# A change to a kernel

A Trainium2 kernel in raw Bass. Each change is traced through the code before it is run; then its result is given, and at the end why.

## The inputs

From the reference program:

~~~python
kernel_name = 'mk_vit_tower_d1_tok_img256_r4_299e37'
~~~

The reference program's inputs, by name, type and shape:

~~~text
x: float32 [64, 64, 64, 1]
L0_tok_p_w: float32 [3, 32]
L0_tok_p_b: float32 [32]
L0_tok_fw1: float32 [4, 32, 32, 12, 12, 2]
L0_tok_fw2: float32 [4, 32, 32, 12, 12, 2]
L0_tok_w_w: float32 [4, 32, 32]
L0_tok_w_b: float32 [4, 32]
L0_tok_bn_g: float32 [4, 32]
L0_tok_bn_b: float32 [4, 32]
L0_tok_q_w: float32 [32, 1]
L0_tok_q_b: float32 [1]
L0_attn_W_qkv: float32 [64, 192]
L0_attn_b_qkv: float32 [192]
L0_attn_W_out: float32 [64, 64]
L0_attn_b_out: float32 [64]
L0_ffn_Wg: float32 [8, 64]
L0_ffn_bg: float32 [8]
L0_ffn_W1: float32 [8, 256, 64]
L0_ffn_b1: float32 [8, 256]
L0_ffn_W2: float32 [8, 64, 256]
L0_ffn_b2: float32 [8, 64]
~~~

## The kernel

This version passes the check below. Parts that the changes do not touch are left out, as marked.

~~~python
from contextlib import ExitStack
import numpy as np
# ... lines 3 to 8 stand in the diff
P = 128
BANKS = 8
B, S, C = 64, 64, 32
LAYERS, M = 4, 12
KX = 2 * M
XQ, XR = 4, 16
BQ, B2 = 4, 2
CH = BQ * B2
CHUNKS = B // CH
COLS = CH * XR * S
QUART = COLS // 4
PAIRS = CHUNKS // 2
XB = 3 * B
STAGE = 3 * BQ * 144
STAGED = CHUNKS - 1
PIECE = 12
KYG = M // 4
E, H, D = 8, 256, 64
# ... lines 27 to 32 left out
def forward_jobs(c, first=False, last=False):
    over_y = [("dfty", c + 1, j) for j in range(8)]
    if first:
# ... lines 36 to 43 left out
def inverse_jobs(c, first=False, last=False):
    back = [("back", c + 1, bq, ri) for bq in range(BQ) for ri in range(2)]
    idft = [("idftx", c + 1, j) for j in range(8)]
    if first:
# ... lines 48 to 68 left out
FWD_FIRST = forward_jobs(0, first=True)
FWD_PAIR = forward_jobs(0) + forward_jobs(1)
FWD_LAST = forward_jobs(0) + forward_jobs(1, last=True)
MIX = [("mix", j) for j in range(KYG * KX // 3)]
INV_FIRST = inverse_jobs(0, first=True)
INV_PAIR = inverse_jobs(0) + inverse_jobs(1)
INV_LAST = inverse_jobs(0) + inverse_jobs(1, last=True)
for seg in (FIELD, FWD_FIRST, FWD_PAIR, FWD_LAST, MIX, INV_FIRST, INV_PAIR, INV_LAST):
    assert len(seg) % BANKS == 0
# ... lines 78 to 87 left out
for j in range(8):
    TAIL += [("xnT", j)] + ([("qkv", 2 * j - 2), ("qkv", 2 * j - 1)] if j else [])
TAIL += [("qkv", 14), ("qkv", 15), ("knorm", 0)] + [("kv", j) for j in range(8)] + [("qT", 0), ("qT", 1)]
for j in range(8):
    TAIL += [("attnT", j)] + ([("qT", j + 2)] if j < 6 else []) + ([("proj", (j - 3) // 2)] if j in (3, 5) else [])
TAIL += [("proj", 2), ("proj", 3)] + [("x2T", j) for j in range(5)] + [("gate", 0)]
TAIL += [("x2T", j) for j in range(5, 8)] + [("gate", 1)] + [("combT", j) for j in range(4)]
TAIL_ACT = ("xnT", "qkv", "qT", "attnT", "x2T", "combT")
def tail_no(kind, j):
    return TAIL.index((kind, j))
# ... lines 98 to 104 stand in the diff
        def sb(name, cols, parts=P):
            return ctx.enter_context(nc.sbuf_tensor(name, [parts, cols], F32))
        def sem(name):
            return ctx.enter_context(nc.semaphore(name))
        bank = [ctx.enter_context(nc.psum_tensor(f"bank{i}", [P, 512], F32)) for i in range(BANKS)]
# ... lines 110 to 115 stand in the diff
        area_pt = sb("area_pt", 2 * 4096)
        area_p, area_t = area_pt[:, 0:4096], area_pt[:, 4096:8192]
        area_s = sb("area_s", 2 * STAGE)
        fy = sb("fy", 2 * 2 * M)
        gx = sb("gx", 2 * 96)
        fyt = sb("fyt", 2 * P)
        gxf = sb("gxf", 2 * 96)
# ... lines 123 to 125 left out
        ident = sb("ident", P)
# ... lines 127 to 129 left out
        pw = sb("pw", 4 * P + KYG * P)
# ... lines 131 to 138 left out
        xs = area_x
        os_ = area_o
        stage = [area_s[:, 0:STAGE], area_s[:, STAGE:2 * STAGE]]
        fy_out = [area_s[:, 0:96 * C], area_o[:, COLS:COLS + 96 * C]]
        turned = area_t
        v_fwd = area_v
        v_t = [area_o[:, 0:COLS], area_pt[:, :]]
        v_inv = [area_v[:, :], area_x[:, 0:COLS]]
        pix_inv = [area_p, area_x[:, COLS:COLS + 4096]]
        W = PIECE * 2 * P
        w_slot = [area_v[:, 0:W], area_v[:, W:2 * W], area_p[:, 0:W], area_s[:, 0:W]]
        W_PLAN = [0, 1, 3, 2, 3, 2]
        fpix = area_o[:, 0:2048]
        fpos = area_o[:, 2048:2432]
        f_y = [area_o[:, COLS + 384 * k:COLS + 384 * (k + 1)] for k in range(2)]
        f_x = [area_o[:, COLS + 768 + 384 * k:COLS + 768 + 384 * (k + 1)] for k in range(2)]
        READ_ORDER = [CHUNKS - 2, CHUNKS - 1] + list(range(CHUNKS - 2))
        v_last = [[a[:, QUART * q:QUART * (q + 1)] for q in range(4)] for a in (area_v, area_x, area_o)]
        READ_BUF = [0, 1, 2, 3, 0, 1, 2, 1]
        v_last.append([area_o[:, COLS:COLS + QUART], area_o[:, COLS + QUART:COLS + 2 * QUART],
                       area_p[:, 0:QUART], area_p[:, QUART:2 * QUART]])
        hq = [area_t[:, 0:2048], area_x[:, COLS:COLS + 2048]]
        h = area_t[:, 2048:4096]
        vv = area_x[:, 0:2048]
        wk = area_x[:, 6144:12288]
        xnT = area_v[:, 0:4096]
        qT = area_v[:, 4096:8192]
# ... lines 166 to 174 stand in the diff
        wq_s = area_s[:, 0:192]
        wo_s = area_s[:, 192:256]
        wg_s = area_s[:, 256:264]
# ... lines 178 to 184 stand in the diff
        v_in = [[sem(f"v_in{p}{q}") for q in range(4)] for p in range(2)]
        v_out = [[sem(f"v_out{p}{q}") for q in range(4)] for p in range(2)]
        wc_in = sem("wc_in")
        w_in = [sem(f"w_in{k}") for k in range(4)]
        t_zero = sem("t_zero")
        wf_mm = sem("wf_mm")
# ... lines 191 to 206 left out
        tail_in = sem("tail_in")
# ... lines 208 to 214 left out
        rows_set = sem("rows_set")
        pe_tail = sem("pe_tail")
        act_tail = sem("act_tail")
        dve_tail = sem("dve_tail")
        s_step = sem("s_step")
        s_root = sem("s_root")
# ... lines 221 to 227 stand in the diff
        y_cp = sem("y_cp")
        y_turn = sem("y_turn")
        y_done = sem("y_done")
        out_done = sem("out_done")
        passed = {e: sem(f"passed_{e}") for e in ("pe", "dve", "pool", "sp")}
        def stop_for(eng, name, signal, value):
            eng.wait_ge(signal, value)
            eng.sem_inc(passed[name], 1)
        CONSTS = [(fy[:, :], c_fy), (gx[:, :], c_g), (fyt[:, :], c_fyt), (gxf[:, :], c_gf), (fyi[:, :], c_fyi), (ident[:, :], c_id), (avg[:, :], c_avg),
                  (ones[:, :], c_ones), (image[:, :], c_image), (gi[0:96, :], c_gi), (pw[:, 0:4 * P], p_t), (pw[0:48, 4 * P:], p_e),
                  (chan[:, 0:LAYERS], w_b), (chan[:, LAYERS:2 * LAYERS], bn_g), (chan[:, 2 * LAYERS:3 * LAYERS], bn_b),
                  (qbd[:, 0:32], q_bd), (qbd[:, 32:33], q_b)]
# ... lines 240 to 247 left out
        INV_IN = len(INV_FIRST) // 2
# ... lines 249 to 265 left out
        def _(sp):
            for dst, src in CONSTS:
                sp.dma_start(dst, src).then_inc(const_in, 16)
            sp.dma_start(wconv[:, :], w_bd[0]).then_inc(wc_in, 16)
            sp.dma_start(fpix, x_t).then_inc(fpix_in, 16)
            sp.dma_start(fpos, c_pos).then_inc(fpix_in, 16)
# ... lines 272 to 277 left out
            def weights(m, piece):
                k = W_PLAN[piece]
                src = spec_w[:, piece * W:(piece + 1) * W] if m is None else \
# ... lines 281 to 297 left out
            def mixing(m):
                base = at_mix(m)
# ... lines 300 to 314 left out
            def inverse(m):
                fetch = load_field if m is None else load
                base = at_mix(m)
# ... lines 318 to 332 left out
            with sp.Fori(0, LAYERS - 1) as m:
# ... lines 334 to 342 left out
                sp.dma_start(wconv[:, :], w_bd[bass.ds(m + 1, 1)].rearrange("a p n -> (a p) n")).then_inc(wc_in, 16)
# ... lines 344 to 376 left out
            for dst, src in ((wq_s, wqkv), (wo_s, wout), (wg_s, wgate), (b2_s, b2)):
                sp.dma_start(dst, src).then_inc(tail_in, 16)
# ... lines 379 to 383 left out
            for k in range(CHUNKS):
                if k < 3:
                    sp.wait_ge(read_mm, 4 * (k + 1))
                    load_last(k + 4)
                if k == 5:
                    sp.wait_ge(read_mm, 4 * 6)
                    load_last(7)
                read_out_store(sp, k)
                if k >= 1:
# ... lines 393 to 399 stand in the diff
                sp.dma_start(comb_dram.rearrange("e (i ab t) -> ab e i t", ab=2, t=512)[ab],
                             cT[ab * D:ab * D + E, :].rearrange("e (i t) -> e i t", t=512)).then_inc(comb_out, 16)
            sp.wait_ge(comb_out, 32)
# ... lines 403 to 409 stand in the diff
                if i >= 1:
                    final_store(sp, i - 1)
            final_store(sp, 3)
            sp.wait_ge(out_done, 16 * 4)
        @block.tensor
        def _(pe):
            pe.wait_ge(const_in, CONST_READY)
            pe.wait_ge(wc_in, 16)
            for q in range(4):
                mm = pe.matmul(bank[0][:, q * P:(q + 1) * P], pw[:, q * P:(q + 1) * P], wconv[:, :],
                               start=True, stop=True)
            mm.then_inc(wf_mm, 1)
# ... lines 422 to 426 left out
            def run(seg, half_base, m, i=0):
                for j, job in enumerate(seg):
                    pe.wait_ge((act_job, dve_job)[j % 2], half_base + (j // 2 + 1))
                    product(seg, half_base, m, i, j, job)
            def product(seg, half_base, m, i, j, job):
                kind = job[0]
                ps = bank[j % BANKS]
                if kind == "fdfty":
                    c = job[1]
                    if c == 0:
                        pe.wait_ge(fpix_in, 32)
                        for f in range(3):
                            pe.matmul(ps[:, 96 + f * 48:96 + (f + 1) * 48], fpos[:, f * P:(f + 1) * P], fy[:, 0:48],
                                      start=True, stop=True)
                    for hf in range(2):
                        mm = pe.matmul(ps[:, hf * 48:(hf + 1) * 48], fpix[:, (2 * c + hf) * P:(2 * c + hf + 1) * P],
                                       fy[:, 0:48], start=True, stop=True)
                elif kind == "fdftx":
                    c = job[1]
                    emptied(half_base, place(seg, "fdfty", c))
                    for hb2 in range(4):
                        for ri in range(2):
                            at = hb2 * 96 + ri * 48
                            mm = pe.matmul(ps[0:48, hb2 * 96:(hb2 + 1) * 96], f_y[c % 2][:, at:at + 48],
                                           gxf[:, ri * 96:(ri + 1) * 96], start=(ri == 0), stop=(ri == 1))
                elif kind == "lift":
# ... lines 453 to 455 left out
                    at = (2 * hf + b2_) * 96
                    for kyg in range(KYG):
                        mm = pe.matmul(ps[:, kyg * 96:(kyg + 1) * 96], pw[0:48, (4 + kyg) * P:(5 + kyg) * P],
                                       f_x[c % 2][0:48, at:at + 96], start=True, stop=True)
                elif kind == "dfty":
# ... lines 461 to 464 left out
                    for k in range(4):
                        for half in range(2):
                            mm = pe.matmul(ps[:, k * P:(k + 1) * P], src[:, :, half, 4 * n + k],
                                           fyt[:, half * P:(half + 1) * P], start=(half == 0), stop=(half == 1))
                elif kind == "dftx":
# ... lines 470 to 472 left out
                    for kyg in range(KYG):
                        for ri in range(2):
                            at = bq * 768 + ri * 384 + kyg * P
                            mm = pe.matmul(ps[:, kyg * 96:(kyg + 1) * 96], fy_out[c][:, at:at + P],
                                           gx[:, ri * 96:(ri + 1) * 96], start=(ri == 0), stop=(ri == 1))
                elif kind == "mix":
# ... lines 479 to 486 left out
                    for k in range(3):
                        g = 3 * n + k
                        for ri in range(2):
                            at = (g % PIECE * 2 + ri) * P
                            x_at = g * XB + (1 - ri) * B
                            mm = pe.matmul(ps[:, k * P:(k + 1) * P], w_slot[W_PLAN[n // 4]][:, at:at + P],
                                           xs[:, x_at:x_at + P], start=(ri == 0), stop=(ri == 1))
                elif kind == "back":
# ... lines 495 to 500 left out
                    for kyg in range(KYG):
                        at = kyg * 576 + bq * 144 + ri * 48
# ... lines 503 to 506 left out
                        mm = pe.transpose(ps[0:96, kyg * P:(kyg + 1) * P], src, ident[:, :])
                elif kind == "idftx":
# ... lines 509 to 512 left out
                    for k in range(4):
                        mm = pe.matmul(ps[:, k * P:(k + 1) * P], src[:, :, 4 * n + k], gi[0:96, :],
                                       start=True, stop=True)
                else:
# ... lines 517 to 523 left out
                    for k in range(2):
                        at = (XR * k + n) * P
                        pe.matmul(ps[:, :].rearrange("p (q b y) -> p q b y", q=BQ, b=B2)[:, :, k],
                                  pix_inv[c][:, at:at + P], fyi[:, :], start=(k == 0), stop=False)
                    at, w = n * 512, wconv[:, :]
                    if m is None:
                        at, w = 3 * QUART + n % 4 * 512, wfield[:, n // 4 * P:(n // 4 + 1) * P]
                    mm = pe.matmul(ps[:, :], w, v_inv[c][:, at:at + 512], start=False, stop=True)
                mm.then_inc(pe_job, 1)
            def inverse(m):
# ... lines 534 to 540 left out
                pe.matmul(bank[7][:, 0:1], avg[:, :], bnw[:, 0:1], start=True, stop=True).then_inc(bn_mm, 1)
                pe.wait_ge(bn_dev, layer(m) + 1)
                pe.matmul(bank[7][:, 8:9], avg[:, :], bnw[:, 2:3], start=True, stop=True).then_inc(bn_mm, 1)
# ... lines 544 to 554 left out
            pe.matmul(bank[7][:, 0:1], wfield[:, 0:P], qbd[:, 0:1], start=True, stop=True).then_inc(bn_mm, 1)
            pe.wait_ge(a_ready, 2)
            for c in range(CHUNKS):
                if c >= 2:
                    pe.wait_ge(fin_in[c - 2], 64)
                for g in range(4):
                    n = 4 * c + g
                    if n >= BANKS:
                        pe.wait_ge((read_act, read_dve)[n % 2], (n - BANKS) // 2 + 1)
                    for j in range(4):
                        mm = pe.matmul(bank[n % BANKS][32 * j:32 * j + 32, :], a32[:, :],
                                       v_last[READ_BUF[c]][g][:, j * 512:(j + 1) * 512], start=True, stop=True)
                    mm.then_inc(read_mm, 1)
            pe.wait_ge(read_act, 2 * CHUNKS)
            pe.wait_ge(read_dve, 2 * CHUNKS)
            def start_tail(kind, j):
                n = tail_no(kind, j)
                if n >= BANKS:
                    tail_wait(n - BANKS)
                return bank[n % BANKS]
            def tail_wait(n):
                a, d = tail_count(n)
                if a:
# ... lines 578 to 588 stand in the diff
                if kind in ("xnT", "qT", "x2T"):
                    if j % 4 == 0 and kind != "qT":
# ... lines 591 to 597 stand in the diff
                        pe.wait_ge(s_step, 1)
                        pe.wait_ge(rows_set, 1)
                    tail_wait(tail_no("xnT", j // 2))
                    for k in range(2):
                        t = 2 * j + k
                        mm = pe.matmul(ps[:, k * 192:(k + 1) * 192], xnT[:, t * P:(t + 1) * P], wq_s,
                                       start=True, stop=True)
                elif kind == "knorm":
                    pe.wait_ge(k_sq, 1)
                    for t in range(TILES):
                        mm = pe.matmul(ps[0:D, 2 * t:2 * t + 2], sq[:, t * D:(t + 1) * D], image[:, :],
                                       start=True, stop=True)
                elif kind == "kv":
                    for k in range(8):
                        t, b = 8 * (j % 4) + k, j // 4
                        mm = pe.matmul(ps[0:D, k * D:(k + 1) * D], k_v[64 * b:64 * b + 64, t, 1, :],
                                       vv[64 * b:64 * b + 64, t * D:(t + 1) * D], start=True, stop=True)
                elif kind == "attnT":
                    tail_wait(tail_no("qT", j))
                    if j == 0:
                        pe.wait_ge(rows_set, 2)
                    for k in range(8):
                        b = 8 * j + k
                        at = (32 * (b % 2) + b // 2) * D
                        pe.matmul(ps[0:D, k * D:(k + 1) * D], kvs[:, at:at + D], qT[:, b * D:(b + 1) * D],
                                  start=(k == 0), stop=False)
                    mm = pe.matmul(ps[0:D, :], wq_s[:, 128:192], xnT[:, j * 512:(j + 1) * 512],
                                   start=False, stop=True)
                elif kind == "proj":
                    tail_wait(tail_no("attnT", 2 * j + 1))
                    for k in range(8):
                        t = 8 * j + k
                        mm = pe.matmul(ps[:, k * D:(k + 1) * D], atT[:, t * P:(t + 1) * P], wo_s, start=True, stop=True)
                elif kind == "gate":
                    tail_wait(tail_no("x2T", 4 * j + 3))
                    for k in range(16):
                        t = 16 * j + k
                        mm = pe.matmul(ps[:, k * E:(k + 1) * E], xnT[:, t * P:(t + 1) * P], wg_s,
                                       start=True, stop=True)
                else:
                    if j == 0:
                        pe.wait_ge(s_step, 7)
                    for k in range(4):
                        mm = pe.transpose(ps[:, k * P:(k + 1) * P], xn[:, (4 * j + k) * P:(4 * j + k + 1) * P], ident[:, :])
                mm.then_inc(pe_tail, 1)
            pe.wait_ge(tail_in, 16 * 4)
# ... lines 644 to 661 stand in the diff
                for t in range(4):
# ... lines 663 to 677 stand in the diff
                                           hb[e % 2][:, ab * 1024 + half * 512:ab * 1024 + (half + 1) * 512],
# ... lines 679 to 685 stand in the diff
            turn_back(3)
        def unload(copy, neg, add_bias, j, job):
            kind = job[0]
            ps = bank[j % BANKS]
            if kind == "fdfty":
                if job[1] == 0:
                    for k in range(2):
                        for hf in range(2):
                            copy(f_y[k].rearrange("p (h m f) -> p h m f", h=2, f=4)[:, hf, :, 1:4],
                                 ps[:, 96:240].rearrange("p (f m) -> p m f", f=3))
                return copy(f_y[job[1] % 2].rearrange("p (m f) -> p m f", f=4)[:, :, 0], ps[:, 0:96])
            if kind == "fdftx":
                return copy(f_x[job[1] % 2][0:48, :], ps[0:48, 0:384])
            if kind == "dfty":
                _, c, n = job
                dst = fy_out[c % 2].rearrange("p (m c) -> p c m", c=C)
                return copy(dst[:, 4 * n:4 * n + 4, :], ps[:, :].rearrange("p (c m) -> p c m", c=4)[:, :, 0:96])
            if kind == "back":
                _, c, bq, ri = job
                at = bq * 1024 + ri * 384
                return copy(turned[0:96, at:at + 384], ps[0:96, 0:384])
            if kind == "idftx":
                _, c, n = job
                dst = pix_inv[c % 2].rearrange("p (m o) -> p o m", o=C)
                return copy(dst[:, 4 * n:4 * n + 4, :], ps[:, :].rearrange("p (o m) -> p o m", o=4))
            if kind == "mix":
                n = job[1]
                kyg, kx = 3 * n // KX, 3 * n % KX
                dst = os_[:, :].rearrange("p (g q m k) -> p g k m q", g=KYG, m=3 * B2, k=KX)[:, kyg, kx:kx + 3]
                src = ps[:, 0:384].rearrange("p (k m q) -> p k m q", k=3, m=2 * B2)
# ... lines 716 to 719 left out
            return add_bias(v_inv[c][:, n * 512:(n + 1) * 512], ps[:, :])
        def unload_spectra(copy, neg, j, job, chunk):
            src = bank[j % BANKS][:, 0:288].rearrange("p (k r q) -> p k r q", r=2, q=2)
            if job[0] == "lift":
                at = chunk * BQ + (job[3] * 32 + 2 * job[2])
                dst = xs[:, :].rearrange("p (k r b) -> p k r b", r=3, b=B)[:, :, :, at:at + 2]
            else:
                at = chunk * BQ + job[2]
                cols = slice(at, at + 1) if isinstance(at, int) else bass.ds(at, 1)
                dst = xs[:, :].rearrange("p (k r e b) -> p k r e b", r=3, e=B2, b=B // B2)[:, :, :, :, cols]\
# ... lines 730 to 733 left out
        def _(act):
            def copy(dst, src):
                return act.activation(dst, src, ACT.Copy)
            def neg(dst, src):
                return act.activation(dst, src, ACT.Copy, scale=-1.0)
# ... lines 739 to 751 left out
            def relu(at):
                act.activation(at, at, ACT.Relu, bias=sc[:, 1:2], scale=sc[:, 0:1]).then_inc(v_act, 1)
# ... lines 754 to 764 left out
            def inverse(m):
                first = (lambda q: lambda: relu_inverse(m, 0, 0, q))
                run(MIX, at_mix(m), 0, m is not None and {22: first(0)})
                run(INV_FIRST, at_inv(m), 0, m is not None and {4: first(1), 10: first(2), 14: first(3)})
                def extra(i, c):
                    if m is None:
                        return {}
                    base = 32 * c
                    return four(relu_inverse, [base + k for k in (6, 12, 18, 24)], m, i, c + 1)
# ... lines 774 to 779 left out
            act.sem_inc(act_job, 4)
            act.wait_ge(wf_mm, 1)
            act.activation(wfield[:, :], bank[0][:, :], ACT.Copy).then_inc(wf_cp, 1)
# ... lines 783 to 798 left out
            for c in range(CHUNKS):
                for g in (0, 2):
# ... lines 801 to 804 left out
                    act.activation(hq[c % 2][:, g * 512:(g + 1) * 512], bank[n % BANKS][:, :], ACT.Identity,
                                   bias=bnw[:, 12:13]).then_inc(read_act, 1)
# ... lines 807 to 809 left out
            def root_half(step, half):
                at = 16 * half
                root(step, small[:, 320 + at:336 + at], small[:, 288 + at:304 + at])
            root_half(1, 0)
            for n, (kind, j) in enumerate(TAIL):
                if kind in TAIL_ACT:
                    act.wait_ge(pe_tail, n + 1)
                    ps = bank[n % BANKS]
                    if kind == "qkv":
                        src = ps[:, 0:384].rearrange("p (t a c) -> p t a c", a=3, c=D)
                        act.activation(wk[:, 512 * (j // 2) + 256 * (j % 2):512 * (j // 2) + 256 * (j % 2) + 256]
                                       .rearrange("p (t a c) -> p t a c", a=2, c=D), src[:, :, 0:2], ACT.Square)
# ... lines 822 to 828 stand in the diff
                    root_half(2, 1)
                if (kind, j) == ("qkv", 15):
                    act.wait_ge(s_step, 3)
                    act.activation(sq.rearrange("p (t c) -> p t c", c=D),
                                   wk[:, 0:4096].rearrange("p (t a c) -> p t a c", a=2, c=D)[:, :, 1], ACT.Square)\
                       .then_inc(k_sq, 1)
                    root(3, small[:, 320:352], small[:, 288:320])
                    root(4, small[0:D, 448:512], small[0:D, 384:448])
                if (kind, j) == ("attnT", 7):
                    root_half(5, 0)
                if (kind, j) == ("x2T", 3):
                    root_half(6, 1)
                if (kind, j) == ("x2T", 7):
                    act.wait_ge(s_root, 7)
                    act.activation(small[:, 320:352], small[:, 288:320], ACT.Exp).then_inc(a_step, 1)
            act.sem_inc(hid_relu, 4)
            act.sem_inc(y_cp, 1)
            with act.Fori(0, 4) as i:
                for e in range(E):
# ... lines 848 to 855 stand in the diff
                act.activation(yT, bank[4][:, :], ACT.Copy).then_inc(y_cp, 1)
        @block.vector
        def _(dve):
            chained = [0]
            def link(ins):
                chained[0] += 1
                ins.then_inc(dve_chain, 1)
                dve.wait_ge(dve_chain, chained[0])
            def copy(dst, src):
                return dve.tensor_copy(dst, src)
            def neg(dst, src):
                return dve.tensor_scalar(dst, src, -1.0, None, ALU.mult)
            def add_bias(dst, src):
                return dve.tensor_scalar(dst, src, wb_now[:, 0:1], None, ALU.add)
            def stat(seg, half_base, m, i, c, n):
# ... lines 871 to 875 left out
                at = i * 192 + (c * 96 + n * 6)
                cols = slice(at, at + 6) if isinstance(at, int) else bass.ds(at, 6)
                dve.bn_stats(stats[:, cols], v_inv[c][:, n * 512:(n + 1) * 512]).then_inc(stat_done, 1)
            def turn(m, i, c, q):
                stop_for(dve, "dve", v_act, m * V_ACT + i * 8 + (4 * c + q + 1))
                at = slice(q * QUART, (q + 1) * QUART)
                dve.transpose(v_t[c % 2][:, at], v_fwd[:, at]).then_inc(v_tp, 1)
            def run(seg, half_base, m=None, i=0, turns={}):
                for j, job in enumerate(seg):
# ... lines 885 to 898 left out
            def batch_norm(m, wait_at):
# ... lines 900 to 905 left out
                def column(k):
                    return chan[:, k:k + 1] if m is None else chan[:, bass.ds(m + (k + 1), 1)]
                stop_for(dve, "dve", stat_done, n * (16 * CHUNKS) + 16 * CHUNKS)
                step(dve.bn_aggr(bnw[:, 0:2], stats[:, :]))
                dve.sem_inc(bn_agg, 1)
# ... lines 911 to 915 left out
                dve.sem_inc(bn_dev, 1)
                dve.wait_ge(bn_mm, n * 2 + 2)
                step(dve.tensor_scalar(bnw[:, 3:4], bank[7][:, 8:9], BN_EPS, None, ALU.add))
                dve.sem_inc(bn_var, 1)
# ... lines 920 to 929 left out
                dve.sem_inc(sc_ready, 1)
# ... lines 931 to 937 left out
            dve.sem_inc(dve_job, 4)
# ... lines 939 to 944 left out
            with dve.Fori(0, LAYERS - 1) as m:
# ... lines 946 to 952 left out
                with dve.Fori(0, PAIRS - 1) as i:
                    run(FWD_PAIR, at_fwd(m) + FWD_IN + i * (len(FWD_PAIR) // 2), m, i,
                        {**{k: (2, q) for q, k in enumerate((3, 5, 7, 9))},
                         **{k: (3, q) for q, k in enumerate((15, 17, 19, 21))}})
# ... lines 957 to 960 left out
            def root_of(dst, a, r, tmp, a_val, floor=None):
                dve.sem_inc(s_root, 1)
                dve.wait_ge(a_step, a_val)
# ... lines 964 to 966 left out
                link(dve.tensor_tensor(tmp, tmp, a, ALU.mult))
                link(dve.tensor_tensor(tmp, tmp, r, ALU.add))
                link(dve.tensor_scalar(tmp, tmp, 0.5, floor, ALU.mult, ALU.max) if floor is not None
                     else dve.tensor_scalar(tmp, tmp, 0.5, None, ALU.mult))
                link(dve.reciprocal(dst, tmp))
            def wide(ap):
                return ap.rearrange("p (t y) -> p t y", y=D)
            def spread(ap):
                return ap.unsqueeze(2).to_broadcast([P, ap.shape[1], D])
            def norm_rows(half, a_val):
                mean, var, r, tmp, inv = (small[:, 256 + 32 * k + 16 * half:272 + 32 * k + 16 * half] for k in range(5))
                hh, xx, ss = (a[:, 1024 * half:1024 * (half + 1)] for a in (h, xn, sq))
                link(dve.tensor_reduce(mean, wide(hh), AX.X, ALU.add))
                link(dve.tensor_scalar(mean, mean, 1.0 / D, None, ALU.mult))
                link(dve.tensor_tensor(wide(xx), wide(hh), spread(mean), ALU.subtract))
                link(dve.tensor_tensor(ss, xx, xx, ALU.mult))
                link(dve.tensor_reduce(var, wide(ss), AX.X, ALU.add))
# ... lines 984 to 989 stand in the diff
            dve.sem_inc(a_ready, 1)
            dve.wait_ge(bn_mm, 2 * LAYERS + 1)
            link(dve.tensor_tensor(bnw[:, 12:13], bank[7][:, 0:1], qbd[:, 32:33], ALU.add))
            dve.sem_inc(a_ready, 1)
            dve.wait_ge(tail_in, 16 * 4)
            wq2 = wq_s[:, 0:128].rearrange("p (a c) -> p a c", a=2)
            link(dve.tensor_reduce(small[:, 256:258], wq2, AX.X, ALU.add))
            link(dve.tensor_scalar(small[:, 256:258], small[:, 256:258], 1.0 / D, None, ALU.mult))
            link(dve.tensor_tensor(wq2, wq2, small[:, 256:258].unsqueeze(2).to_broadcast([P, 2, D]),
                                   ALU.subtract))
            for c in range(CHUNKS):
# ... lines 1001 to 1003 left out
                for g in (1, 3):
# ... lines 1005 to 1008 left out
                    dve.tensor_scalar(hq[c % 2][:, g * 512:(g + 1) * 512], bank[n % BANKS][:, :], bnw[:, 12:13],
                                      None, ALU.add).then_inc(read_dve, 1)
            dve.wait_ge(h_in[1], 64)
            norm_rows(1, 2)
            qk2 = wk[:, 0:4096].rearrange("p (t a c) -> p t a c", a=2, c=D)
            sums = small[:, 512:576]
            sums2 = sums.rearrange("p (t a) -> p t a", a=2)
            for half in range(2):
                dve.wait_ge(act_tail, tail_count(tail_no("qkv", 8 * half + 7))[0])
                link(dve.tensor_reduce(sums2[:, 16 * half:16 * (half + 1)], qk2[:, 16 * half:16 * (half + 1)],
                                       AX.X, ALU.add))
            link(dve.tensor_scalar(sums, sums, 1e-7, None, ALU.add))
            link(dve.reciprocal(sums, sums))
            link(dve.tensor_tensor(qk2[:, :, 1], qk2[:, :, 1], spread(sums2[:, :, 1]), ALU.mult))
            dve.sem_inc(s_step, 1)
            link(dve.tensor_tensor(wide(xn), qk2[:, :, 0], qk2[:, :, 0], ALU.mult))
            link(dve.tensor_reduce(small[:, 288:320], wide(xn), AX.X, ALU.add))
            for _ in range(2):
                link(dve.tensor_tensor(small[:, 288:320], small[:, 288:320], sums2[:, :, 0], ALU.mult))
            root_of(small[:, 256:288], small[:, 288:320], small[:, 320:352], small[:, 352:384], 3, floor=1e-12)
            link(dve.tensor_tensor(small[:, 256:288], small[:, 256:288], sums2[:, :, 0], ALU.mult))
            link(dve.tensor_tensor(wide(xn), qk2[:, :, 0], spread(small[:, 256:288]), ALU.mult))
            dve.sem_inc(s_step, 1)
            n = tail_no("knorm", 0)
            dve.wait_ge(pe_tail, n + 1)
            dve.tensor_copy(small[0:D, 384:448].rearrange("p (b t) -> p b t", b=2),
                            bank[n % BANKS][0:D, 0:64].rearrange("p (t b) -> p b t", b=2)).then_inc(dve_tail, 1)
            dve.wait_ge(dve_tail, tail_count(n)[1])
            root_of(small[0:D, 640:704], small[0:D, 384:448], small[0:D, 448:512], small[0:D, 576:640], 4, floor=1e-12)
            link(dve.tensor_scalar(small[0:D, 640:704], small[0:D, 640:704], float(S) ** -0.5, None, ALU.mult))
            for j in range(8):
                n = tail_no("kv", j)
                dve.wait_ge(pe_tail, n + 1)
# ... lines 1042 to 1047 stand in the diff
                    dve.wait_ge(pe_tail, n + 1)
                    hs = h[:, j * 512:(j + 1) * 512]
                    dve.tensor_tensor(hs, bank[n % BANKS][:, :], hs, ALU.add).then_inc(dve_tail, 1)
                dve.wait_ge(dve_tail, tail_count(n)[1])
                norm_rows(half, 5 + half)
            m1, dm, ex, den, pr = (small[:, 256 + 32 * k:288 + 32 * k] for k in range(5))
            pr2 = small[:, 416:448]
            def each(ap):
                return ap.rearrange("p (t e) -> p t e", e=E)
            def per(ap):
                return ap.unsqueeze(2).to_broadcast([P, TILES, E])
# ... lines 1059 to 1065 stand in the diff
                link(dve.tensor_reduce(top, each(score), AX.X, ALU.max))
                link(dve.tensor_tensor(each(hot), each(score), per(top), ALU.is_equal))
                link(dve.tensor_tensor(hot, hot, rank, ALU.mult))
                link(dve.tensor_reduce(tmp, each(hot), AX.X, ALU.max))
                link(dve.tensor_tensor(each(hot), each(rank), per(tmp), ALU.is_equal))
            pick(hot1, m1, den)
            link(dve.scalar_tensor_tensor(out=score, in0=hot1, scalar=-3.0e38, in1=score, op0=ALU.mult, op1=ALU.add))
            pick(hot2, pr, den)
            link(dve.tensor_tensor(dm, pr, m1, ALU.subtract))
            dve.sem_inc(s_root, 1)
            dve.wait_ge(a_step, 7)
            link(dve.tensor_scalar(den, ex, 1.0, None, ALU.add))
            link(dve.reciprocal(pr, den))
            link(dve.tensor_tensor(pr2, pr, ex, ALU.mult))
            link(dve.tensor_tensor(each(hot1), each(hot1), per(pr), ALU.mult))
            link(dve.tensor_tensor(each(hot2), each(hot2), per(pr2), ALU.mult))
            for ab in range(2):
                link(dve.tensor_tensor(xn.rearrange("p (i t ab c) -> p ab i t c", i=4, t=4, ab=2)[:, ab, :, :, 0:E],
                                       hot1.rearrange("p (i ab t e) -> p ab i t e", ab=2, t=4, e=E)[:, ab],
# ... lines 1085 to 1098 stand in the diff
                hs = hs.rearrange("p (a t d) -> p t a d", a=2, d=D)
# ... lines 1100 to 1109 stand in the diff
        @block.gpsimd
        def _(pool):
            src = os_[:, :].rearrange("p (g n) -> p g n", g=KYG)
            def copy(chunk, c):
                at = chunk * 576
                cols = slice(at, at + 576) if isinstance(at, int) else bass.ds(at, 576)
                pool.tensor_copy(stage[c].rearrange("p (g n) -> p g n", g=KYG), src[:, :, cols]).then_inc(stage_cp, 1)
            def inverse(m):
# ... lines 1118 to 1121 left out
                with pool.Fori(0, PAIRS - 1) as i:
                    base = at_inv(m) + INV_IN + i * (len(INV_PAIR) // 2)
                    stop_for(pool, "pool", pe_job, base * 2 + 1)
                    copy(i * 2 + 2, 0)
                    stop_for(pool, "pool", pe_job, base * 2 + (place(INV_PAIR, "back", 1, BQ - 1, 1) + 1))
# ... lines 1127 to 1134 left out
            pool.memset(xnT[D:P, :], 1.0).then_inc(rows_set, 1)
            pool.wait_ge(read_mm, 4 * 7)
            pool.memset(atT[D:P, :], 1.0)
            pool.memset(kvs[D:P, :], 0.0)
            pool.memset(qT[D:P, :], 0.0).then_inc(rows_set, 1)
            pool.wait_ge(pe_tail, tail_no("x2T", 7) + 1)
            for e in range(E):
                pool.memset(rank.rearrange("p (t e) -> p t e", e=E)[:, :, e], float(E - e))
            pool.memset(xn, 0.0).then_inc(rows_set, 1)
def _constants():
# ... lines 1145 to 1147 left out
    kx = np.concatenate([np.arange(M), np.arange(S - M, S)])
# ... lines 1149 to 1154 left out
    for b in range(BQ):
        fyt[b, :, :, b, 0] = np.cos(th).reshape(2, S // 2, M).transpose(1, 0, 2)
        fyt[b, :, :, b, 1] = -np.sin(th).reshape(2, S // 2, M).transpose(1, 0, 2)
    th = 2 * np.pi * np.outer(x_of, kx) / S
    g = np.zeros((2, 2, S, 2, 2, KX))
# ... lines 1160 to 1174 left out
    at = np.linspace(0.0, 1.0, S, dtype=f32)
# ... lines 1176 to 1189 left out
def _layout(i):
    f32 = np.float32
    a = {k: np.asarray(v) for k, v in i.items()}
    x = a["x"].reshape(CHUNKS, BQ, B2, XQ, XR, S)
# ... lines 1194 to 1196 left out
    fields[..., 1] = pos.reshape(XQ, XR, 1)
    fields[..., 2] = pos
    fields[..., 3] = 1.0
    x_f = np.zeros((CHUNKS, 4, 32, XR // 4 * CH * S), f32)
    x_f[:, :, 0:16] = fields.transpose(0, 4, 3, 6, 1, 2, 5).reshape(CHUNKS, 4, 4, XQ, 4, -1)\
        .transpose(0, 1, 3, 4, 2, 5).reshape(CHUNKS, 4, 16, -1)
    p4 = np.concatenate([a["L0_tok_p_w"], a["L0_tok_p_b"][None]], 0)
    p_t = np.zeros((XQ, C, 4, 4, 32), f32)
    wbd = np.zeros((LAYERS, XQ, C, XQ, C), f32)
    qbd = np.zeros((XQ, C, 32), f32)
    for q in range(XQ):
        for k in range(4):
            p_t[q, :, k, k, 4 * q:4 * q + 4] = p4.T
        wbd[:, q, :, q] = a["L0_tok_w_w"]
        qbd[q, :, q] = a["L0_tok_q_w"][:, 0]
    p_e = np.zeros((KYG, 4, 4, KYG, 4, C), f32)
    w = np.concatenate([a["L0_tok_fw1"], a["L0_tok_fw2"]], 3).reshape(LAYERS, C, C, KX, KYG, 4, 2)
    spec = np.zeros((4, C, LAYERS, KYG, KX, 2, 4, C), f32)
    for k in range(4):
        spec[k, ..., k, :] = w[:, :, :, :, :, k].transpose(1, 0, 4, 3, 5, 2)
        for g in range(KYG):
            p_e[g, k, :, g, k] = p4
    def channels(t):
        return np.tile(t.T, (XQ, 1))
    def under(wm, bias):
        return np.concatenate([wm, bias[None], np.zeros((P - D - 1, len(bias)), f32)], 0)
    w1 = a["L0_ffn_W1"].reshape(E * H, D).T
    w2 = a["L0_ffn_W2"].reshape(E, D, 2, P).transpose(3, 0, 2, 1).reshape(P, -1)
    b2 = np.zeros((2, D, 2, D), f32)
    b2[0, 0:E, 0] = b2[1, 0:E, 1] = a["L0_ffn_b2"]
    return {
        "x_f": x_f.reshape(CHUNKS, P, -1),
        "x_t": x.transpose(2, 5, 0, 1, 3, 4).reshape(P, -1),
        "p_t": p_t.reshape(P, -1),
        "p_e": p_e.reshape(48, -1),
        "w_bd": wbd.reshape(LAYERS, P, P),
        "w_b": channels(a["L0_tok_w_b"]),
        "spec_w": spec.reshape(P, -1),
        "bn_g": channels(a["L0_tok_bn_g"]),
        "bn_b": channels(a["L0_tok_bn_b"]),
        "q_bd": qbd.reshape(P, 32),
# ... lines 1238 to 1245 stand in the diff
def kernel(**inputs):
    import concourse.bacc as _bacc
    from concourse.bass_utils import run_bass_kernel_spmd as _run
    data = {**_layout(inputs), **_constants()}
    nc = _bacc.Bacc("TRN2", target_bir_lowering=False, num_devices=1)
    arrays, args = {}, {}
# ... lines 1252 to 1255 left out
    build(nc, **args)
    r = _run(nc, [arrays], core_ids=[0])
    return r.results[0]["out_0"]
~~~

## The check

Each version is built for the chip and then run in the instruction-level simulator with its race detector on. The run must end, and the outputs must be finite and agree with the reference within bounds. A version can fail by a data race, a semaphore race, a deadlock, NaN or inf, wrong values, a read of memory that it has not written, or a refusal by the build. The simulator fills memory that was never written with NaN and refuses most reads of bytes that still belong to an earlier tile.

## Change 1, to the kernel above

~~~diff
--- before.py
+++ after.py
@@ -3,6 +3,9 @@
 import concourse.bass as bass
 from concourse import mybir
 F32 = mybir.dt.float32
+F32R = mybir.dt.float32r
+I32 = mybir.dt.int32
+HIGH = -4096
 ALU = mybir.AluOpType
 ACT = mybir.ActivationFunctionType
 AX = mybir.AxisListType
@@ -98,7 +101,7 @@
 def tail_count(n):
     a = sum(k in TAIL_ACT for k, _ in TAIL[:n + 1])
     return a, n + 1 - a
-def build(nc, x_f, x_t, c_pos, p_t, p_e, w_bd, w_b, spec_w, bn_g, bn_b, q_bd, q_b, wqkv, wout, wgate, w1t, w2t, b2,
+def build(nc, x_f, x_t, c_pos, p_t, p_e, w_bd, w_b, spec_w, bn_g, bn_b, q_bd, q_b, wqkv, wout, wgate, w1t, w2t, b1, bg, b2,
           c_fy, c_fyt, c_g, c_gf, c_gi, c_fyi, c_id, c_avg, c_ones, c_image, out):
     ctx = ExitStack()
     with ctx:
@@ -110,6 +113,7 @@
         u_dram = nc.dram_tensor("u_scratch", [CHUNKS, P, COLS], F32, kind="Internal").ap()
         h_dram = nc.dram_tensor("h_scratch", [B, S, S], F32, kind="Internal").ap()
         comb_dram = nc.dram_tensor("comb_scratch", [E, B * S], F32, kind="Internal").ap()
+        base = (nc.sbuf_base + 31) // 32 * 32
         area_x = sb("area_x", KYG * KX * XB)
         area_o = sb("area_o", KYG * KX * XB)
         area_v = sb("area_v", COLS)
@@ -166,9 +170,11 @@
         atT = area_o[:, 0:4096]
         cT = area_v[:, 4096:6144]
         sq = wk[:, 4096:6144]
+        xhl = wk[:, 0:4096]
         score, rank, hot1, hot2 = (wk[:, 256 * k:256 * (k + 1)] for k in range(4))
         kvs = area_o[:, 4096:8192]
         w1s = area_o[:, 8192:10240]
+        w1_high = area_x[:, 10240:12288]
         w2s = area_o[:, 10240:11264]
         hb = [area_p[:, 0:2048], area_p[:, 2048:4096]]
         xn = area_p[:, 2048:4096]
@@ -178,7 +184,13 @@
         b2_s = area_s[:, 264:392]
         yT = area_s[:, 512:1024]
         small = area_s[:, 1536:2304]
-        xe = [area_o[:, 4096 + 1024 * k:5120 + 1024 * k] for k in range(2)]
+        def in_area(name, area_cols, at, cols):
+            return nc.alloc_sbuf_tensor_at(name, [P, cols], F32R, offset=base + 4 * (area_cols + at))
+        w1_high_r = in_area("w1_high_r", 0, 10240, 2048)
+        w1_rest_r = in_area("w1_rest_r", KYG * KX * XB, 8192, 2048)
+        xnT_r = in_area("xnT_r", 2 * KYG * KX * XB, 0, 4096)
+        b1s = area_s[:, 1024:1040]
+        bg_s = area_s[:, 1040:1048]
         cb = area_x[:, 0:8192]
         const_in = sem("const_in")
         fpix_in = sem("fpix_in")
@@ -221,7 +233,7 @@
         a_step = sem("a_step")
         comb_out = sem("comb_out")
         cb_in = [sem(f"cb_in{e}") for e in range(E)]
-        x_e = sem("x_e")
+        hid_scaled = sem("hid_scaled")
         hid_mm = sem("hid_mm")
         hid_relu = sem("hid_relu")
         y_mm = sem("y_mm")
@@ -393,7 +405,7 @@
                     load_h(k - 1)
             load_h(CHUNKS - 1)
             sp.wait_ge(read_mm, 4 * CHUNKS)
-            for dst, src in ((w1s, w1t), (w2s, w2t)):
+            for dst, src in ((w1s, w1t), (w2s, w2t), (b1s, b1), (bg_s, bg)):
                 sp.dma_start(dst, src).then_inc(tail_in, 16)
             sp.wait_ge(act_tail, tail_count(len(TAIL) - 1)[0])
             for ab in range(2):
@@ -403,7 +415,7 @@
             for i in range(4):
                 for e in range(E):
                     if i >= 1:
-                        sp.wait_ge(x_e, 16 * (i - 1) + 2 * e + 2)
+                        sp.wait_ge(hid_scaled, 16 * (i - 1) + 2 * e + 2)
                     sp.dma_start(cb[:, e * 1024:(e + 1) * 1024],
                                  comb_dram[e:e + 1, i * 1024:(i + 1) * 1024].to_broadcast([P, 1024]))\
                       .then_inc(cb_in[e], 16)
@@ -578,11 +590,11 @@
                     pe.wait_ge(act_tail, a)
                 if d:
                     pe.wait_ge(dve_tail, d)
-            def flip(kind, j, src):
+            def flip(kind, j, src, width):
                 ps = start_tail(kind, j)
                 for k in range(4):
                     t = 4 * j + k
-                    mm = pe.transpose(ps[0:D, k * P:(k + 1) * P], src[:, t * D:(t + 1) * D], ident[:, :])
+                    mm = pe.transpose(ps[0:width, k * P:(k + 1) * P], src[:, t * width:(t + 1) * width], ident[:, :])
                 mm.then_inc(pe_tail, 1)
             k_v = wk[:, 0:4096].rearrange("p (t a c) -> p t a c", a=2, c=D)
             def tail_job(kind, j):
@@ -591,7 +603,7 @@
                         pe.wait_ge(s_step, {"xnT": 1, "x2T": 5}[kind] + j // 4)
                     if kind == "qT" and j == 0:
                         pe.wait_ge(s_step, 4)
-                    return flip(kind, j, xn)
+                    return flip(kind, j, xhl, P) if kind == "x2T" else flip(kind, j, xn, D)
                 ps = start_tail(kind, j)
                 if kind == "qkv":
                     if j == 0:
@@ -644,18 +656,20 @@
             for kind, j in TAIL:
                 tail_job(kind, j)
             tail_wait(len(TAIL) - 1)
-            pe.wait_ge(tail_in, 16 * 6)
-            pe.sem_inc(hid_mm, 8)
+            pe.wait_ge(tail_in, 16 * 8)
             pe.sem_inc(y_mm, 2)
             pe.sem_inc(y_turn, 1)
-            def hidden(i, e):
+            def hidden(i, e, first):
                 for ab in range(2):
-                    pe.wait_ge(x_e, i * 16 + (2 * e + ab + 1))
+                    at = i * 1024 + ab * 512
+                    x_in = xnT_r[:, at:at + 512] if first else xnT_r[:, bass.ds(at, 512)]
                     for half in range(2):
                         n = 4 * e + 2 * ab + half
                         pe.wait_ge(hid_relu, i * 32 + (n + 1))
-                        pe.matmul(bank[n % 4][:, :], w1s[:, e * H + half * P:e * H + (half + 1) * P],
-                                  xe[e % 2][:, ab * 512:(ab + 1) * 512], start=True, stop=True).then_inc(hid_mm, 1)
+                        for part, w in enumerate((w1_high_r, w1_rest_r)):
+                            mm = pe.matmul(bank[n % 4][:, :], w[:, e * H + half * P:e * H + (half + 1) * P],
+                                           x_in, start=(part == 0), stop=(part == 1))
+                        mm.then_inc(hid_mm, 1)
             def turn_back(i):
                 stop_for(pe, "pe", y_cp, i + 2)
                 stop_for(pe, "pe", y_done, i + 1)
@@ -663,15 +677,15 @@
                     mm = pe.transpose(bank[5][:, t * P:(t + 1) * P], yT[:, t * P:(t + 1) * P], ident[:, :])
                 mm.then_inc(y_turn, 1)
             def experts(i, first):
-                hidden(i, 0)
-                hidden(i, 1)
+                hidden(i, 0, first)
+                hidden(i, 1, first)
                 if not first:
                     turn_back(i + -1)
                 pe.wait_ge(y_cp, i + 1)
                 weights = cT[:, i * 512:(i + 1) * 512] if first else cT[:, bass.ds(i * 512, 512)]
                 pe.matmul(bank[4][:, :], b2_s, weights, start=True, stop=False)
                 for e in range(E):
-                    pe.wait_ge(hid_relu, i * 32 + (4 * e + 8))
+                    pe.wait_ge(hid_scaled, i * 16 + (2 * e + 2))
                     for half in range(2):
                         for ab in range(2):
                             mm = pe.matmul(bank[4][ab * D:(ab + 1) * D, :], w2s[:, (2 * e + half) * D:(2 * e + half + 1) * D],
@@ -679,7 +693,7 @@
                                            start=False, stop=(e == E - 1 and half == 1))
                     mm.then_inc(y_mm, 1)
                     if e + 2 < E:
-                        hidden(i, e + 2)
+                        hidden(i, e + 2, first)
             experts(0, True)
             with pe.Fori(1, 4) as i:
                 experts(i, False)
@@ -822,7 +836,7 @@
                         act.activation(vv[:, j * P:(j + 1) * P].rearrange("p (t c) -> p t c", c=D), src[:, :, 2],
                                        ACT.Copy).then_inc(act_tail, 1)
                     else:
-                        dst, rows = {"xnT": (xnT, D), "qT": (qT, D), "attnT": (atT, D), "x2T": (xnT, D),
+                        dst, rows = {"xnT": (xnT, D), "qT": (qT, D), "attnT": (atT, D), "x2T": (xnT_r, P),
                                      "combT": (cT, P)}[kind]
                         act.activation(dst[0:rows, j * 512:(j + 1) * 512], ps[0:rows, :], ACT.Copy).then_inc(act_tail, 1)
                 if (kind, j) == ("qkv", 1):
@@ -848,8 +862,9 @@
                     act.wait_ge(y_mm, i * 8 + (e + 1))
                     for k in range(4):
                         n = 4 * e + k
-                        act.wait_ge(hid_mm, i * 32 + (n + 9))
-                        act.activation(hb[e % 2][:, k * 512:(k + 1) * 512], bank[n % 4][:, :], ACT.Relu)\
+                        act.wait_ge(hid_mm, i * 32 + (n + 1))
+                        act.activation(hb[e % 2][:, k * 512:(k + 1) * 512], bank[n % 4][:, :], ACT.Relu,
+                                       bias=b1s[:, 2 * e + k % 2:2 * e + k % 2 + 1])\
                            .then_inc(hid_relu, 1)
                 act.wait_ge(y_mm, i * 8 + 10)
                 act.wait_ge(y_turn, i + 1)
@@ -984,6 +999,11 @@
                 link(dve.tensor_scalar(var, var, 1.0 / D, LN_EPS, ALU.mult, ALU.add))
                 root_of(inv, var, r, tmp, a_val)
                 link(dve.tensor_tensor(wide(xx), wide(xx), spread(inv), ALU.mult))
+                if a_val >= 5:
+                    parts = xhl[:, 2048 * half:2048 * (half + 1)].rearrange("p (t a y) -> p t a y", a=2, y=D)
+                    link(dve.tensor_scalar(parts[:, :, 0].bitcast(I32), wide(xx).bitcast(I32), HIGH, None,
+                                           ALU.bitwise_and))
+                    link(dve.tensor_tensor(parts[:, :, 1], wide(xx), parts[:, :, 0], ALU.subtract))
                 dve.sem_inc(s_step, 1)
             link(dve.tensor_scalar(a32[:, :], qbd[:, 0:32], sc[:, 0:1], None, ALU.mult))
             link(dve.tensor_scalar(wfield[:, 0:P], ones[:, :], sc[:, 1:2], None, ALU.mult))
@@ -1042,6 +1062,10 @@
                 dve.tensor_tensor(wide(kvs[0:D, j * 512:(j + 1) * 512]), wide(bank[n % BANKS][0:D, :]),
                                   small[0:D, 640 + 8 * j:648 + 8 * j].unsqueeze(2).to_broadcast([D, 8, D]),
                                   ALU.mult).then_inc(dve_tail, 1)
+            dve.wait_ge(tail_in, 16 * 8)
+            link(dve.tensor_scalar(w1_high.bitcast(I32), w1s.bitcast(I32), HIGH, None, ALU.bitwise_and))
+            link(dve.tensor_tensor(w1_rest_r[:, :], w1s, w1_high, ALU.subtract))
+            link(dve.tensor_copy(w1_high_r[:, :], w1_high))
             for half in range(2):
                 for j in (2 * half, 2 * half + 1):
                     n = tail_no("proj", j)
@@ -1059,7 +1083,8 @@
             for j in range(2):
                 n = tail_no("gate", j)
                 dve.wait_ge(pe_tail, n + 1)
-                dve.tensor_copy(score[:, j * P:(j + 1) * P], bank[n % BANKS][:, 0:P]).then_inc(dve_tail, 1)
+                dve.tensor_tensor(each(score[:, j * P:(j + 1) * P]), each(bank[n % BANKS][:, 0:P]),
+                                  bg_s.unsqueeze(1).to_broadcast([P, 16, E]), ALU.add).then_inc(dve_tail, 1)
             dve.wait_ge(dve_tail, tail_count(n)[1])
             dve.wait_ge(rows_set, 3)
             def pick(hot, top, tmp):
@@ -1085,14 +1110,14 @@
                                        hot2.rearrange("p (i ab t e) -> p ab i t e", ab=2, t=4, e=E)[:, ab], ALU.add))
             dve.sem_inc(s_step, 1)
             dve.sem_inc(y_done, 1)
-            def scale(i, e, first):
+            def scale(i, e):
                 dve.wait_ge(cb_in[e], i * 16 + 16)
-                dve.wait_ge(hid_mm, i * 32 + (4 * e + 4))
                 for ab in range(2):
-                    at = i * 1024 + ab * 512
-                    x_in = xnT[:, at:at + 512] if first else xnT[:, bass.ds(at, 512)]
-                    dve.tensor_tensor(xe[e % 2][:, ab * 512:(ab + 1) * 512], x_in,
-                                      cb[:, e * 1024 + ab * 512:e * 1024 + (ab + 1) * 512], ALU.mult).then_inc(x_e, 1)
+                    dve.wait_ge(hid_relu, i * 32 + (4 * e + 2 * ab + 6))
+                    hid = hb[e % 2][:, ab * 1024:(ab + 1) * 1024].rearrange("p (h t) -> p h t", h=2)
+                    at = e * 1024 + ab * 512
+                    dve.tensor_tensor(hid, hid, cb[:, at:at + 512].unsqueeze(1).to_broadcast([P, 2, 512]), ALU.mult)\
+                       .then_inc(hid_scaled, 1)
             def finish(i, last):
                 dve.wait_ge(y_turn, i + 2)
                 hs = h[:, i * 512:(i + 1) * 512] if last else h[:, bass.ds(i * 512, 512)]
@@ -1100,10 +1125,10 @@
                 dve.tensor_tensor(hs, bank[5][:, :].rearrange("p (t a d) -> p t a d", a=2, d=D), hs, ALU.add)\
                    .then_inc(y_done, 1)
             for e in range(E):
-                scale(0, e, True)
+                scale(0, e)
             with dve.Fori(1, 4) as i:
                 for e in range(E):
-                    scale(i, e, False)
+                    scale(i, e)
                     if e == 2:
                         finish(i + -1, False)
             finish(3, True)
@@ -1238,8 +1263,10 @@
         "q_b": np.tile(a["L0_tok_q_b"].reshape(1, 1), (P, 1)),
         "wqkv": under(a["L0_attn_W_qkv"], a["L0_attn_b_qkv"]),
         "wout": under(a["L0_attn_W_out"], a["L0_attn_b_out"]),
-        "wgate": under(a["L0_ffn_Wg"].T, a["L0_ffn_bg"]),
-        "w1t": under(w1, a["L0_ffn_b1"].reshape(-1)),
+        "wgate": np.concatenate([a["L0_ffn_Wg"].T] * 2, 0),
+        "w1t": np.concatenate([w1] * 2, 0),
+        "b1": a["L0_ffn_b1"].reshape(2 * E, P).T,
+        "bg": np.tile(a["L0_ffn_bg"], (P, 1)),
         "w2t": w2,
         "b2": b2.reshape(P, P),
     }
~~~

### Trace

1. Hunks in the diff's order.
 - New names F32R, I32 and HIGH = -4096.
 - `build` gains `b1` and `bg`.
 - `base` is taken before `area_x`, the first SBUF area.
 - `xhl = wk[:, 0:4096]` and `w1_high = area_x[:, 10240:12288]` are added.
 - `xe` goes. `in_area` aliases `w1_high_r`, `w1_rest_r` and `xnT_r` are added, with `b1s` and `bg_s` in area_s.
 - Semaphore `x_e` becomes `hid_scaled`.
 - SP loads four tensors on `tail_in` instead of two, and gates cb reloads on `hid_scaled`.
 - PE: `flip` takes a width; the hidden layer becomes two float32r products from `xnT_r`; the second product waits on `hid_scaled`.
 - ACT: x2T writes all P rows of `xnT_r`; relu takes bias `b1s`; the hid_mm offset goes.
 - DVE: `norm_rows` splits xn into `xhl`; w1 is split before the proj loop; the gate adds `bg_s`; `scale` multiplies hb in place.
 - Host: wgate and w1t are doubled by rows; b1 and bg are added.

2. Do the aliases land on the intended bytes? area_x has KYG*KX*XB = 3*24*192 = 13824 columns, area_o has the same, and area_v follows. `w1_high_r` is at column 10240 of area_x. `w1_rest_r` is at 13824+8192, which is area_o column 8192, the place of w1s. `xnT_r` is at 27648, which is area_v column 0, the place of xnT. area_x and area_o are 55296 bytes each, a multiple of 32, so the arithmetic agrees with areas packed from `base`. How the builder packs them is not printed; nothing printed contradicts it.

3. area_s: yT is 512:1024, b1s 1024:1040, bg_s 1040:1048 and small 1536:2304. b2_s ends at 392. These are disjoint. STAGE is 1728, so area_s has 3456 columns and all fit.

4. tail_in: the first four DMAs give 64 and the next four bring it to 128. PE waits `16 * 8` before the experts, and DVE waits the same before splitting w1. SP issues the second four after read_mm 32, which depends on the read loop only, so there is no cycle. Can the 64 waits be met by the later DMAs? DVE waits for 64 before its part of the read loop, and read_mm cannot reach 32 without that loop's `read_dve`, so 64 has been reached before any later DMA is issued. Closed.

5. xhl is wk columns 0:4096, the old q/k squares. The split comes in `norm_rows` with a_val 5 and 6, after proj. The kv products read k_v earlier on PE, and DVE has waited `pe_tail` for proj, later than kv in TAIL. The earlier reads are finished. `parts` is [P,16,2,64] per half, 2048 columns. x2T j transposes t=4j..4j+3 with width 128, giving rows 0:64 high and 64:128 rest. The waits `s_step` 5 + j//4 cover half 0 for j<4 and half 1 from j=4.

6. score, rank, hot1 and hot2 overlap xhl at wk 0:1024. Gate 0 is placed after x2T 4 and before x2T 5. `score[:, 0:128]` is written then, while x2T 5..7 read t=20..31, columns 2560:4096. x2T 0 already read 0:512, since PE matmuls complete in program order and DVE waits for gate 0. The pool writes rank after pe_tail of x2T 7. This closes.

7. xnT rows 64:128 held ones and are now overwritten by x2T. The last reader needing ones is attnT, and it precedes x2T on PE, so ACT's pe_tail wait orders the write. The gate reads all rows against doubled Wg, giving high plus rest, with the bias added on DVE. Correct.

8. Who writes `w1_high`, and does it survive? DVE issues, after kv:
 `link(dve.tensor_scalar(w1_high.bitcast(I32), w1s.bitcast(I32), HIGH, ...))`
 `link(dve.tensor_tensor(w1_rest_r[:, :], w1s, w1_high, ALU.subtract))`
 `link(dve.tensor_copy(w1_high_r[:, :], w1_high))`.
 The range is area_x 10240:12288. Which other names cover it? `wk = area_x[:, 6144:12288]` and `sq = wk[:, 4096:6144]`, and 6144+4096 = 10240, so sq is area_x 10240:12288, exactly w1_high. Earlier users of sq (knorm) are done: DVE waited pe_tail for knorm. But later users exist. Directly after the split comes `for half in range(2)`, ending in `norm_rows(half, 5 + half)`. Inside it, `ss` is sq[:, 1024*half:1024*(half+1)], and `link(dve.tensor_tensor(ss, xx, xx, ALU.mult))` writes it.
 Half 0 overwrites w1_high columns 0:1024 (experts 0 to 3); half 1 overwrites 1024:2048 (experts 4 to 7). Nothing printed afterwards rewrites w1_high_r.

9. Could the hidden products read before the overwrite? No. PE runs them after all TAIL jobs, and x2T waits s_step 5 and 6, which follow both norm_rows calls. On every schedule `w1_high_r` holds the squared centred values of the token rows. The DVE writes are linked, and PE reads behind s_step, so this is ordered and no race. The values are finite and written.

10. Effect: hidden = garbage.T @ x + (w1 - w1_high).T @ x. The main part of W1 is lost, and squares of order 1 take its place over 128 contraction rows. The output is far off, in all experts.

11. The remaining semaphores. hid_relu starts at 4 and relu n raises it to n+5. `scale` waits 4e+2ab+6, that is n=4e+2ab+1, right. PE bank reuse waits n+1, that is relu n-4, right. hid_mm has no seed now and ACT waits n+1. At i=0, e=0, PE waits hid_scaled 2 and DVE raises it after relu 3. At e=7 it waits 16, and the counts carry i*16. In a middle trip, i=1 e=2, ACT waits y_mm 11, which is seed 2 plus 8 plus 1: y of e=0. That guards hb[0] too. finish(i-1) at e==2 needs y_turn i+1 from turn_back(i-1), issued by PE before its e loop. No cycle.

12. cb reload for i≥1 waits 16(i-1)+2e+2, the last scale of that e. cb ends at area_x 8192, below 10240. xe's region is no longer used. b1s reaches ACT through PE's tail_in wait and hid_mm.

13. Legality: both matmul operands are float32r, 512 columns, one bank, with start and stop over two parts. Their producers write through float32r names. The masks go through int32 views; the Trainium skill says an immediate in raw-bit mode is a raw 32-bit pattern. How the builder encodes -4096 is not shown. A build refusal remains a small possibility.

14. Ranking: the certain fault is step 8, the high half of W1 overwritten by sq in norm_rows before its only use. It is ordered, finite and silent, so the forecast is wrong values. A build refusal over float32r is only a possibility.

Verdict before the run: it gives wrong values (chance of passing: 4 in 100).

### Result

The version read memory that it had not written, or went out of bounds.

~~~text
RuntimeError: Attempt to read data for sbuf tensor area_v (id: 8) accessed memory that's potentially conflicting with
  - xnT_r_51 (line 188, 
~~~

## Trying a fix

The message, cut after line 188, refuses a read named `area_v` (id 8) of bytes that conflict with `xnT_r_51`. The x2T copies in ACT now write `xnT_r`, bytes 0:4096 columns of area_v. The next product, `gate`, still reads them as `xnT`, a slice of area_v. Mere overlap is not refused: `fpix` in area_o is read early although `w1_rest_r` overlaps area_o. The line that set it off is the x2T destination. The gate must read under the owning name; a float32 view of `xnT_r` keeps its product exact and leaves the float32r writes. No other printed area_v read covers those columns afterwards. The same pattern follows behind it: step 8 found `sq` writes over `w1_high_r` in `norm_rows`. The split must come after both calls; `w1_high` then lasts, without relying on unprinted space.

~~~diff
--- before.py
+++ after.py
@@ -645,5 +645,5 @@
                     for k in range(16):
                         t = 16 * j + k
-                        mm = pe.matmul(ps[:, k * E:(k + 1) * E], xnT[:, t * P:(t + 1) * P], wg_s,
+                        mm = pe.matmul(ps[:, k * E:(k + 1) * E], xnT_r[:, t * P:(t + 1) * P].bitcast(F32), wg_s,
                                        start=True, stop=True)
                 else:
@@ -1063,8 +1063,4 @@
                                   small[0:D, 640 + 8 * j:648 + 8 * j].unsqueeze(2).to_broadcast([D, 8, D]),
                                   ALU.mult).then_inc(dve_tail, 1)
-            dve.wait_ge(tail_in, 16 * 8)
-            link(dve.tensor_scalar(w1_high.bitcast(I32), w1s.bitcast(I32), HIGH, None, ALU.bitwise_and))
-            link(dve.tensor_tensor(w1_rest_r[:, :], w1s, w1_high, ALU.subtract))
-            link(dve.tensor_copy(w1_high_r[:, :], w1_high))
             for half in range(2):
                 for j in (2 * half, 2 * half + 1):
@@ -1075,4 +1071,8 @@
                 dve.wait_ge(dve_tail, tail_count(n)[1])
                 norm_rows(half, 5 + half)
+            dve.wait_ge(tail_in, 16 * 8)
+            link(dve.tensor_scalar(w1_high.bitcast(I32), w1s.bitcast(I32), HIGH, None, ALU.bitwise_and))
+            link(dve.tensor_tensor(w1_rest_r[:, :], w1s, w1_high, ALU.subtract))
+            link(dve.tensor_copy(w1_high_r[:, :], w1_high))
             m1, dm, ex, den, pr = (small[:, 256 + 32 * k:288 + 32 * k] for k in range(5))
             pr2 = small[:, 416:448]
~~~

The gate reads the tensor that x2T wrote, through the view call the change already uses on other slices. The moved split is linked on DVE before `s_step` reaches 7, and PE waits for 7 at combT 0, ahead of every hidden product; no count changes. The remaining risks are that a float32 view of a float32r tensor is treated differently by build or simulator, and that the untested expert loop hides another fault. A pass is likelier than not. Chance of passing: 79 in 100.

The patched version passed the check.

The run confirms that the patched version passes; it was not run on a chip. The gate hunk only renames a read already ordered. The moved split cures the `w1_high` overwrite; neither hunk was tested alone.

The cause's `fpix` proof is wrong: `fpix = area_o[:, 0:2048]` shares no bytes with `w1_rest_r` at 8192:10240. Reads through `area_v[:, 0:W]` before the tail, over `xnT_r` bytes, show it.

## Why change 1 failed

The rule comes from the stated check and the message: most reads under one tensor of bytes last written under another are refused, and the gate's was. Before the change, x2T was written and the gate read through `xnT`, one name, so nothing conflicted.

On a chip the gate read would be harmless: `tail_wait(tail_no("x2T", 4 * j + 3))` already orders it, and the addresses agree. Only the checker objects to it.

The other fault, which a chip would meet too (not run), has its own rule: a buffer filled early must have no writer of other data under any name until its last reader. The old kernel kept no weights over `sq`, and `w1s` lay apart in area_o.

The trace in hindsight. Step 7 went wrong. It took the gate's rows as "high plus rest" and closed with "Correct" without asking under which tensor each side names the bytes. Step 2 had just shown that `xnT_r` and `xnT` both start at area_v column 0. Listing the readers of `xnT` after the x2T write would have found the gate.

Step 8's overlap is real, but its damage is felt only in the experts, whose reads of `w1_high_r` come after gate 0, so step 14 ranked it first wrongly. Steps 9 and 14 expected bytes written through `area_x` to be read silently as `w1_high_r`; by the same rule that read might be refused too (not run). The patched version splits W1 after both `norm_rows` calls, so the question does not arise there.

To carry over. When a change adds a second tensor over bytes that already have a name, list every read after the new name's first write, and check that each one uses the name under which those bytes were last written.
